# GpSimd pauses before the row scatters: dropping their completion semaphore and running them in fewer places

A Trainium2 kernel in raw Bass, reviewed for correctness before it was run.

## The reference

~~~python
import numpy as np
import jax
import jax.numpy as jnp
def _softmax(x, axis=-1):
    return jax.nn.softmax(x, axis=axis)
def _gelu(x):
    return jax.nn.gelu(x, approximate=True)
def _silu(x):
    return jax.nn.silu(x)
def _sigmoid(x):
    return jax.nn.sigmoid(x)
def _layernorm(x, axis=-1, eps=1e-05):
    m = jnp.mean(x, axis=axis, keepdims=True)
    v = jnp.var(x, axis=axis, keepdims=True)
    return (x - m) / jnp.sqrt(v + eps)
def _scatter_add(tgt, idx, src, axis=0):
    return tgt.at[idx].add(src)
def _segment_sum(src, seg, n):
    return jax.ops.segment_sum(src, seg, n)
kernel_name = 'mk_pixart_resid_d2_seqx_r8_2afe81'
def setup_inputs(seed: int=0):
    np.random.seed(seed)
    _w = jnp.asarray
    def _rec_inputs():
        import jax
        import jax.numpy as jnp
        _rk = jax.random.key(seed)
        x = -0.0002928 + 1 * jax.random.normal(jax.random.fold_in(_rk, 1), (2, 512, 128), jnp.float32)
        _lenS = 512 - jax.random.randint(jax.random.fold_in(_rk, 7), (2,), 0, max(1, 512 // 4) + 1, jnp.int32)
        _lenS2 = 77 - jax.random.randint(jax.random.fold_in(_rk, 8), (2,), 0, max(1, 77 // 4) + 1, jnp.int32)
        _ctx_1024P = jax.random.normal(jax.random.fold_in(_rk, 11), (2, 16, 128), jnp.float32)
        _ctx_1024c = jax.random.dirichlet(jax.random.fold_in(_rk, 511), 0.3 * jnp.ones((16,), jnp.float32), (2, 77))
        _ctx_1024t = jnp.einsum('bsk,bkd->bsd', _ctx_1024c, _ctx_1024P)
        _ctx_1024t = _ctx_1024t * jax.lax.rsqrt(jnp.mean(jnp.square(_ctx_1024t)) + 1e-12) * 0.953939
        ctx_1024 = -1.39393e-06 + 0.999914 * (_ctx_1024t + 0.3 * jax.random.normal(jax.random.fold_in(_rk, 611), (2, 77, 128), jnp.float32))
        condB_tau = jax.random.uniform(jax.random.fold_in(_rk, 12), (2,), jnp.float32, 0.0, 1.23395)
        fside_BxS2_0 = -0.00205293 + 0.99739 * jax.random.normal(jax.random.fold_in(_rk, 13), (2, 77), jnp.float32)
        return (x, ctx_1024, condB_tau, fside_BxS2_0)
    x, ctx_1024, condB_tau, fside_BxS2_0 = _rec_inputs()
    def _L0_xcond_setup():
        import jax, jax.numpy as jnp
        import numpy as np
        B, S, D, H = (2, 256, 128, 16)
        DK = D // H
        def _split_heads(x):
            b, s, _ = x.shape
            return x.reshape(b, s, H, DK).transpose(0, 2, 1, 3)
        key = jax.random.key(seed)
        ks = jax.random.split(key, 14)
        inp = {'query': jax.random.normal(ks[0], (B, S, D), jnp.float32), 'key': jax.random.normal(ks[1], (B, S, D), jnp.float32), 'value': jax.random.normal(ks[2], (B, S, D), jnp.float32), 'tau': jax.random.uniform(ks[3], (B, 1), jnp.float32, 0.5, 1.5), 'delta': jax.random.normal(ks[4], (B, S), jnp.float32)}
        sc = 1.0 / np.sqrt(D)
        for i, name in enumerate(['q', 'k', 'v', 'o']):
            inp[f'W{name}'] = jax.random.normal(ks[5 + 2 * i], (D, D), jnp.float32) * sc
            inp[f'b{name}'] = jax.random.normal(ks[6 + 2 * i], (D,), jnp.float32) * 0.01
        return inp
    _L0_xcond_all = _L0_xcond_setup()
    _L0_xcond_in = {k: v for k, v in _L0_xcond_all.items() if k in ('Wq', 'bq', 'Wk', 'bk', 'Wv', 'bv', 'Wo', 'bo')}
    del _L0_xcond_all
    def _L0_ffn_setup():
        import jax, jax.numpy as jnp
        import numpy as np
        B, S, D, F, E, R = (4, 256, 128, 512, 8, 4)
        key = jax.random.key(seed)
        ks = jax.random.split(key, 8)
        s_in = 1.0 / np.sqrt(D)
        s_ff = 1.0 / np.sqrt(F)
        return {'hidden_states': jax.random.normal(ks[0], (B, S, D), jnp.float32), 'gate_W': jax.random.normal(ks[1], (E, D), jnp.float32) * s_in, 'gate_b': jnp.zeros((E,), jnp.float32), 'wi_W': jax.random.normal(ks[2], (F, D), jnp.float32) * s_in, 'wi_b': jnp.zeros((F,), jnp.float32), 'wo_W': jax.random.normal(ks[3], (D, F), jnp.float32) * s_ff, 'wo_b': jnp.zeros((D,), jnp.float32), 'lora_A': jax.random.normal(ks[4], (E, R, D), jnp.float32) * s_in, 'lora_B': jax.random.normal(ks[5], (E, F, R), jnp.float32) * 0.02}
    _L0_ffn_all = _L0_ffn_setup()
    _L0_ffn_in = {k: v for k, v in _L0_ffn_all.items() if k in ('gate_W', 'gate_b', 'wi_W', 'wi_b', 'wo_W', 'wo_b', 'lora_A', 'lora_B')}
    del _L0_ffn_all
    def _L1_xcond_setup():
        import jax, jax.numpy as jnp
        import numpy as np
        D_MODEL = 128
        N_HEADS = 16
        key = jax.random.key(seed)
        ks = jax.random.split(key, 16)
        B, L, S, D = (4, 256, 256, D_MODEL)
        inp = {'q': jax.random.normal(ks[0], (B, L, D), jnp.float32), 'k': jax.random.normal(ks[1], (B, S, D), jnp.float32), 'v': jax.random.normal(ks[2], (B, S, D), jnp.float32), 'tau': jax.random.uniform(ks[3], (B, 1), jnp.float32, 0.5, 1.5), 'delta': jax.random.normal(ks[4], (B, S), jnp.float32)}
        s = 1.0 / np.sqrt(D)
        inp['Wq'] = jax.random.normal(ks[5], (D, D), jnp.float32) * s
        inp['bq'] = jnp.zeros((D,), jnp.float32)
        inp['Wk'] = jax.random.normal(ks[6], (D, D), jnp.float32) * s
        inp['bk'] = jnp.zeros((D,), jnp.float32)
        inp['Wv'] = jax.random.normal(ks[7], (D, D), jnp.float32) * s
        inp['bv'] = jnp.zeros((D,), jnp.float32)
        inp['Wo'] = jax.random.normal(ks[8], (D, D), jnp.float32) * s
        inp['bo'] = jnp.zeros((D,), jnp.float32)
        return inp
    _L1_xcond_all = _L1_xcond_setup()
    _L1_xcond_in = {k: v for k, v in _L1_xcond_all.items() if k in ('Wq', 'bq', 'Wk', 'bk', 'Wv', 'bv', 'Wo', 'bo')}
    del _L1_xcond_all
    def _L1_ffn_setup():
        import jax, jax.numpy as jnp
        import numpy as np
        B, S, D = (4, 256, 128)
        E, F = (8, 512)
        key = jax.random.key(seed)
        ks = jax.random.split(key, 5)
        x = jax.random.normal(ks[0], (B, S, D), dtype=jnp.float32)
        switch_w = jax.random.normal(ks[1], (D, E), dtype=jnp.float32) * D ** (-0.5)
        switch_b = jnp.zeros((E,), dtype=jnp.float32)
        w1 = jax.random.normal(ks[2], (E, D, F), dtype=jnp.float32) * D ** (-0.5)
        b1 = jnp.zeros((E, F), dtype=jnp.float32)
        w2 = jax.random.normal(ks[3], (E, F, D), dtype=jnp.float32) * F ** (-0.5)
        b2 = jnp.zeros((E, D), dtype=jnp.float32)
        return {'x': x, 'switch_w': switch_w, 'switch_b': switch_b, 'w1': w1, 'b1': b1, 'w2': w2, 'b2': b2}
    _L1_ffn_all = _L1_ffn_setup()
    _L1_ffn_in = {k: v for k, v in _L1_ffn_all.items() if k in ('switch_w', 'switch_b', 'w1', 'b1', 'w2', 'b2')}
    del _L1_ffn_all
    return {'x': x, 'ctx_1024': ctx_1024, 'condB_tau': condB_tau, 'fside_BxS2_0': fside_BxS2_0, 'L0_xcond_Wq': _L0_xcond_in['Wq'], 'L0_xcond_bq': _L0_xcond_in['bq'], 'L0_xcond_Wk': _L0_xcond_in['Wk'], 'L0_xcond_bk': _L0_xcond_in['bk'], 'L0_xcond_Wv': _L0_xcond_in['Wv'], 'L0_xcond_bv': _L0_xcond_in['bv'], 'L0_xcond_Wo': _L0_xcond_in['Wo'], 'L0_xcond_bo': _L0_xcond_in['bo'], 'L0_ffn_gate_W': _L0_ffn_in['gate_W'], 'L0_ffn_gate_b': _L0_ffn_in['gate_b'], 'L0_ffn_wi_W': _L0_ffn_in['wi_W'], 'L0_ffn_wi_b': _L0_ffn_in['wi_b'], 'L0_ffn_wo_W': _L0_ffn_in['wo_W'], 'L0_ffn_wo_b': _L0_ffn_in['wo_b'], 'L0_ffn_lora_A': _L0_ffn_in['lora_A'], 'L0_ffn_lora_B': _L0_ffn_in['lora_B'], 'L1_xcond_Wq': _L1_xcond_in['Wq'], 'L1_xcond_bq': _L1_xcond_in['bq'], 'L1_xcond_Wk': _L1_xcond_in['Wk'], 'L1_xcond_bk': _L1_xcond_in['bk'], 'L1_xcond_Wv': _L1_xcond_in['Wv'], 'L1_xcond_bv': _L1_xcond_in['bv'], 'L1_xcond_Wo': _L1_xcond_in['Wo'], 'L1_xcond_bo': _L1_xcond_in['bo'], 'L1_ffn_switch_w': _L1_ffn_in['switch_w'], 'L1_ffn_switch_b': _L1_ffn_in['switch_b'], 'L1_ffn_w1': _L1_ffn_in['w1'], 'L1_ffn_b1': _L1_ffn_in['b1'], 'L1_ffn_w2': _L1_ffn_in['w2'], 'L1_ffn_b2': _L1_ffn_in['b2']}
def reference(x, ctx_1024, condB_tau, fside_BxS2_0, L0_xcond_Wq, L0_xcond_bq, L0_xcond_Wk, L0_xcond_bk, L0_xcond_Wv, L0_xcond_bv, L0_xcond_Wo, L0_xcond_bo, L0_ffn_gate_W, L0_ffn_gate_b, L0_ffn_wi_W, L0_ffn_wi_b, L0_ffn_wo_W, L0_ffn_wo_b, L0_ffn_lora_A, L0_ffn_lora_B, L1_xcond_Wq, L1_xcond_bq, L1_xcond_Wk, L1_xcond_bk, L1_xcond_Wv, L1_xcond_bv, L1_xcond_Wo, L1_xcond_bo, L1_ffn_switch_w, L1_ffn_switch_b, L1_ffn_w1, L1_ffn_b1, L1_ffn_w2, L1_ffn_b2):
    import jax
    import jax.numpy as jnp
    def _L0_xcond_ref(query, key, value, tau, delta, Wq, bq, Wk, bk, Wv, bv, Wo, bo):
        import jax, jax.numpy as jnp
        import numpy as np
        B, S, D, H = (2, 256, 128, 16)
        DK = D // H
        def _split_heads(x):
            b, s, _ = x.shape
            return x.reshape(b, s, H, DK).transpose(0, 2, 1, 3)
        q = _split_heads(query @ Wq.T + bq)
        k = _split_heads(key @ Wk.T + bk)
        v = _split_heads(value @ Wv.T + bv)
        scores = jnp.einsum('bhqd,bhkd->bhqk', q, k)
        scores = scores * tau[:, :, None, None] + delta[:, None, None, :]
        scores = scores / jnp.sqrt(jnp.asarray(DK, scores.dtype))
        p_attn = jax.nn.softmax(scores, axis=-1)
        x = jnp.einsum('bhqk,bhkd->bhqd', p_attn, v)
        x = x.transpose(0, 2, 1, 3).reshape(query.shape[0], -1, H * DK)
        return x @ Wo.T + bo
    def _L0_ffn_ref(hidden_states, gate_W, gate_b, wi_W, wi_b, wo_W, wo_b, lora_A, lora_B):
        import jax, jax.numpy as jnp
        import numpy as np
        B, S, D, F, E, R = (4, 256, 128, 512, 8, 4)
        x = hidden_states
        logits = jnp.einsum('bsd,ed->bse', x, gate_W) + gate_b
        top1 = jnp.argmax(jax.nn.softmax(logits, axis=-1), axis=-1)
        base = jnp.einsum('bsd,fd->bsf', x, wi_W) + wi_b
        out = jnp.zeros_like(x)
        for i in range(lora_A.shape[0]):
            lora = jnp.einsum('bsr,fr->bsf', jnp.einsum('bsd,rd->bsr', x, lora_A[i]), lora_B[i])
            inter = jax.nn.relu(base + lora)
            expert_out = jnp.einsum('bsf,df->bsd', inter, wo_W) + wo_b
            mask = (top1 == i).astype(x.dtype)[..., None]
            out = out + mask * expert_out
        return out
    def _L1_xcond_ref(q, k, v, tau, delta, Wq, bq, Wk, bk, Wv, bv, Wo, bo):
        import jax, jax.numpy as jnp
        import numpy as np
        D_MODEL = 128
        N_HEADS = 16
        B, L, D = q.shape
        S = k.shape[1]
        H = N_HEADS
        E = D // H
        qh = (q @ Wq.T + bq).reshape(B, L, H, E)
        kh = (k @ Wk.T + bk).reshape(B, S, H, E)
        vh = (v @ Wv.T + bv).reshape(B, S, H, E)
        scale = 1.0 / np.sqrt(E).astype(np.float32)
        scores = jnp.einsum('blhe,bshe->bhls', qh, kh)
        scores = scores * tau[:, None, None, :] + delta[:, None, None, :]
        a = jax.nn.softmax(scale * scores, axis=-1)
        out = jnp.einsum('bhls,bshd->blhd', a, vh).reshape(B, L, D)
        return out @ Wo.T + bo
    def _L1_ffn_ref(x, switch_w, switch_b, w1, b1, w2, b2):
        import jax, jax.numpy as jnp
        import numpy as np
        B, S, D = (4, 256, 128)
        E, F = (8, 512)
        b, s, d = x.shape
        t = x.reshape(-1, d)
        logits = t @ switch_w + switch_b
        route_prob = jax.nn.softmax(logits, axis=-1)
        route_prob_max = jnp.max(route_prob, axis=-1)
        routes = jnp.argmax(route_prob, axis=-1)
        out = jnp.zeros_like(t)
        n_experts = w1.shape[0]
        for e in range(n_experts):
            h = jax.nn.gelu(t @ w1[e] + b1[e])
            y = h @ w2[e] + b2[e]
            mask = (routes == e)[:, None]
            out = jnp.where(mask, y, out)
        out = out * route_prob_max[:, None]
        return out.reshape(b, s, d)
    x = x + _L0_xcond_ref(_layernorm(x, axis=-1), ctx_1024, ctx_1024, condB_tau[:, None], fside_BxS2_0, L0_xcond_Wq, L0_xcond_bq, L0_xcond_Wk, L0_xcond_bk, L0_xcond_Wv, L0_xcond_bv, L0_xcond_Wo, L0_xcond_bo)
    x = x + _L0_ffn_ref(_layernorm(x, axis=-1), L0_ffn_gate_W, L0_ffn_gate_b, L0_ffn_wi_W, L0_ffn_wi_b, L0_ffn_wo_W, L0_ffn_wo_b, L0_ffn_lora_A, L0_ffn_lora_B)
    x = x + _L1_xcond_ref(_layernorm(x, axis=-1), ctx_1024, ctx_1024, condB_tau[:, None], fside_BxS2_0, L1_xcond_Wq, L1_xcond_bq, L1_xcond_Wk, L1_xcond_bk, L1_xcond_Wv, L1_xcond_bv, L1_xcond_Wo, L1_xcond_bo)
    x = x + _L1_ffn_ref(_layernorm(x, axis=-1), L1_ffn_switch_w, L1_ffn_switch_b, L1_ffn_w1, L1_ffn_b1, L1_ffn_w2, L1_ffn_b2)
    return x
_drawn_inputs = setup_inputs
def setup_inputs(seed=0):
    import zlib
    import numpy as np
    out = dict(_drawn_inputs(seed))
    spreads = {'L0_ffn_gate_b': (0.0, 0.8),
     'L0_ffn_wi_b': (0.0, 0.1),
     'L0_ffn_wo_b': (0.0, 0.1),
     'L1_xcond_bq': (0.0, 0.545),
     'L1_xcond_bk': (0.0, 2.0),
     'L1_xcond_bv': (0.0, 0.1),
     'L1_xcond_bo': (0.0, 0.1),
     'L1_ffn_switch_b': (0.0, 0.28),
     'L1_ffn_b1': (0.0, 0.364),
     'L1_ffn_b2': (0.0, 0.1)}
    factors = {'L0_xcond_bq': 29.482, 'L0_xcond_bk': 64.0, 'L0_xcond_bv': 4.025, 'L0_xcond_bo': 3.399}
    for name, (base, spread) in spreads.items():
        noise = np.random.default_rng([zlib.crc32(name.encode()), seed]).standard_normal(out[name].shape)
        drawn = base * np.exp(spread * noise) if base else spread * noise
        out[name] = jnp.asarray(drawn.astype(out[name].dtype))
    for name, factor in factors.items():
        out[name] = (out[name] * factor).astype(out[name].dtype)
    return out
~~~

## The kernel before

This version passed the check below.

Parts that the change does not touch are left out, as marked.

~~~python
from contextlib import ExitStack
import numpy as np
import concourse.bass as bass
from concourse import mybir
F32 = mybir.dt.float32
F32R = mybir.dt.float32r
BF16 = mybir.dt.bfloat16
I32 = mybir.dt.int32
ALU = mybir.AluOpType
ACT = mybir.ActivationFunctionType
AX = mybir.AxisListType
B = 2
S = 512
D = 128
NQ = S // 128
KEYS = 77
H = 16
DK = D // H
G = 4
HG = H // G
GK = HG * KEYS
HALF = 8
NT = 5
STARTS = [0, 123, 246, 370, 493]
WIDTHS = [123, 123, 124, 123, 123]
TW = 124
GP = 370
PAD = GP - GK
QR = 3 * 32
ONES = QR
KR = QR + 2 + HG
VC = DK + 1
VW = 128
E = 8
R = 4
F = 512
NF = F // 128
EPS = 1e-5
TILES = B * NQ
NSB = NQ + E - 1
NS = B * NSB
RW = 2 * D + 4
R_P, R_ID = 2 * D, 2 * D + 1
LOADS = [(0, 1), (1, 3), (3, 6), (6, NSB)]
NBANK = 4
WARM = 13
BRIDGE_Q, BRIDGE_X = 14, 14
FILL = 3
FILL_N = 160
NHB = 3
NWC = 3
SPARE = HALF * (DK + 1) * 3 + VW
RS8 = 1.0 / float(np.sqrt(np.float32(DK)))
A_K, A_BK = 0, G * QR
A_Q = A_BK + G
A_V, A_O = A_Q + 2 * D, A_Q + 3 * D
A_BQ = A_O + D
A_BV = A_BQ + G
A_N = A_BV + 1
C_ID = 0
C_VM = C_ID + 128
C_KM = C_VM + NT * HALF
C_EW = C_KM + HG
C_TAIL = C_EW + E
C_THR = C_TAIL + 4 * TILES
C_LOW = C_THR + NQ
C_T = C_LOW + E * E
C_TRI = C_T + NSB
C_N = C_TRI + 128
S_DEL, S_TAU, S_SEL = 0, B * KEYS, B * KEYS + B
S_N = S_SEL + 3
R_BO0, R_WOB, R_BO1, R_GB, R_SB = 0, D, 2 * D, 3 * D, 3 * D + E
R_N = R_SB + E
W_GA, W_WI, W_WO = 0, E + E * R, E + E * R + F
W_WIB = W_WO + NF * D
W_N = W_WIB + NF
# ... lines 77 to 91 left out
        sc/1/0/6:8 q/1/1/0:2 sc/1/0/8:10 max/1/1/0 pv/1/0/6 max/1/1/1 pv/1/0/7 max/1/1/2:8 pv/1/0/8 max/1/1/8:10
        mt/1/1/0 pv/1/0/9 sc/1/1/0 on/1/0 max/1/1/10 sc/1/1/1 max/1/1/11:13 sc/1/1/2 max/1/1/13 sc/1/1/3 max/1/1/14
        pv/1/1/0 max/1/1/15 ot/1/0 mt/1/1/1 wo/1/0 pv/1/1/1 ln/3/0 sc/1/1/4:6 pv/1/1/2:4 sc/1/1/6 xn/3/0 pv/1/1/4
        xt/3/0 pv/1/1/5 route/0 sc/1/1/7 pv/1/1/6 prob/0 sc/1/1/8 rank/0 pv/1/1/7 sc/1/1/9 pv/1/1/8:10 on/1/1 tiles/0
        ot/1/1 wo/1/1 ln/3/1 xn/3/1 moe/-1 xt/3/1 moe/0 route/1 moe/1 prob/1 rank/1 tiles/1
    """
    steps = []
    for entry in table.split():
        entry, _, end = entry.partition(":")
        kind, *index = entry.split("/")
        index = [int(i) for i in index]
        steps.append((kind, *index))
        for i in range(index[-1] + 1, int(end)) if end else ():
            steps.append((kind, *index[:-1], i))
    return steps + [("moe", t) for t in range(2, NS + 2)]
def order(steps):
    counts, nth = {}, {}
    for s in steps:
        kind = "x" if s[0] in ("wo", "out") else s[0]
        nth[s] = counts[kind] = counts.get(kind, -1) + 1
        if s[0] == "ln" and s[1] < 3:
            nth["act_ln", s[1], s[2]] = counts["act_ln"] = counts.get("act_ln", -1) + 1
    return nth
def banks(steps):
    uses, times, turn, rotation = {}, [0] * NBANK, 0, NBANK
    for s in steps:
        kind = s[0]
        if kind == "moe":
            rotation = 2
        keys = []
        if kind == "kp":
            keys = [(*s, 0), (*s, 1)]
        elif kind in ("max", "q", "xt", "vp", "mt", "ot", "wo", "gate", "ut", "hid", "out", "route", "rank"):
            keys = [s]
        for k in keys:
            i = turn % rotation
            uses[k] = (i, times[i])
            times[i] += 1
            turn += 1
    return uses
def spare_acc(steps):
    free, last = set(), 0
    for s in steps:
        if s[0] == "pv":
            last = s[3]
        elif s[0] == "warm" and last < 2 * NT - 1:
            free.add(s)
    return free
def build(nc, x, ctx3, att0, att1, consts, small, rows, ffn0w, loraB, sw, w1, b1, w2, b2, empty, out):
    steps = schedule()
    use = banks(steps)
    nth = order(steps)
    free_acc = spare_acc(steps)
    before = {}
    for i in range(NBANK):
        mine = [k for k in use if use[k][0] == i]
        before.update(zip(mine[1:], mine))
    stages = ExitStack()
    with stages:
        def sb(name, shape, dt=F32):
            return stages.enter_context(nc.sbuf_tensor(name, shape, dt))
        def sem(name):
            return stages.enter_context(nc.semaphore(name))
        X = sb("X", [128, B, NQ, D])
        CTX = sb("CTX", [128, B, 3 * KEYS])
        ATT = [sb(f"ATT{l}", [128, A_N]) for l in range(2)]
        CON = sb("CON", [128, C_N])
        ROWS = sb("ROWS", [128, R_N])
        SMALL = sb("SMALL", [128, S_N])
        W0 = sb("W0", [128, W_N])
        LB = sb("LB", [128, F])
        SW = sb("SW", [128, E])
        W1 = sb("W1", [128, E * F])
        B1 = sb("B1", [128, E * NF])
        W2 = sb("W2", [128, E * NF * D])
        B2 = sb("B2", [128, E * D])
        stats = sb("stats", [128, B, NQ, 6])
        mean_var = sb("mean_var", [128, B, NQ, 2])
        logvar = sb("logvar", [128, B, NQ])
        rstd = sb("rstd", [128, B, NQ])
        var_eps = sb("var_eps", [128, B, NQ])
        mhalf = sb("mhalf", [128, NQ])
        eps = sb("eps", [128, 1])
        pause = sb("pause", [128, 320])
        idle = sb("idle", [128, S], BF16)
        XN = sb("XN", [128, B, NQ, D])
        XNT = sb("XNT", [128, B, S])
        tau8 = sb("tau8", [128, B])
        dscaled = sb("dscaled", [128, B * KEYS])
        dhigh = sb("dhigh", [128, B * KEYS], F32R)
        dlow = sb("dlow", [128, B * KEYS])
        Kf = sb("Kf", [QR, G, B, KEYS])
        Ks = sb("Ks", [KR, G, B, KEYS], F32R)
        KG = sb("KG", [KR, B, G, GP], F32R)
        VP = sb("VP", [TW, 2, B, NT, 2, VW])
        QG = sb("QG", [KR, B, G, S], F32R)
        MR = sb("MR", [128, B, NQ, G, 32])
        NP = 3
        P = sb("P", [TW, NP, S])
        rden = sb("rden", [128, B, NQ, H])
        ON = sb("ON", [128, B, NQ, D])
        OT = sb("OT", [128, B, S])
        lg = sb("lg", [128, B, NQ, E])
        lmax = sb("lmax", [128, B, NQ])
        eq = sb("eq", [128, B, NQ, E])
        first = sb("first", [128, B, NQ])
        hot = sb("hot", [128, B, NQ, E])
        U3 = sb("U3", [128, B, NQ, QR])
        U = sb("U", [QR, B, S], F32R)
        LS = sb("LS", [QR, F], F32R)
        HT = sb("HT", [128, B, NF, S])
        ROW = sb("ROW", [128, TILES, RW])
        hotb = sb("hotb", [128, TILES, E], BF16)
        trib = sb("trib", [128, 128], BF16)
        onesb = sb("onesb", [128, 128], BF16)
        above = sb("above", [128, E, NQ])
        tiles_of = sb("tiles_of", [128, E])
        lower = sb("lower", [128, E, E])
        first_tile = sb("first_tile", [128, E])
        end_tile = sb("end_tile", [128, E])
        place = sb("place", [128, NQ, E])
        slot_f = sb("slot_f", [128, NQ])
        slot = sb("slot", [128, TILES], I32)
        past = sb("past", [1, NSB, E])
        tile_f = sb("tile_f", [1, NSB])
        tile_e = sb("tile_e", [1, NS], I32)
        XS = sb("XS", [128, NS, RW])
        XST = sb("XST", [128, 2, 128])
        spare = HT[:, :, :, :].rearrange("p b k n -> p (b k) n")
        W1C, HG1 = spare[:, 0:NWC], spare[:, NWC:NWC + NHB]
        token = sb("token", [128, NS], I32)
        slots = nc.dram_tensor("slots", (NS * 128, RW), F32).ap()
        ex = sb("ex", [128, B, NQ, E])
        esum = sb("esum", [128, B, NQ])
        scores = [stages.enter_context(nc.psum_tensor(f"scores{i}", [128, 512], F32)) for i in range(2)]
        acc = [stages.enter_context(nc.psum_tensor(f"acc{i}", [128, 512], F32)) for i in range(2)]
        shared = [stages.enter_context(nc.psum_tensor(f"shared{i}", [128, 512], F32)) for i in range(NBANK)]
        in_x = [sem(f"in_x{b}") for b in range(B)]
        in_ctx, in_con, in_small, in_w0, in_lb = sem("in_ctx"), sem("in_con"), sem("in_small"), sem("in_w0"), sem("in_lb")
        ones_row = sem("ones_row")
        in_wk = sem("in_wk")
        in_att = [sem(f"in_att{l}") for l in range(2)]
        in_moe, in_rows = sem("in_moe"), sem("in_rows")
        in_w1 = [sem(f"in_w1_{e}") for e in range(E)]
        in_w2 = [sem(f"in_w2_{e}") for e in range(E)]
        idle_ready = sem("idle_ready")
        zeroed = sem("zeroed")
        delta_part = sem("delta_part")
        delta_ready = sem("delta_ready")
        ones_col = sem("ones_col")
        pre_added = sem("pre_added")
        k_high = sem("k_high")
        kg_dve = sem("kg_dve")
        kg_pool = sem("kg_pool")
        full = [sem(f"full{i}") for i in range(NBANK)]
        stats_ready = sem("stats_ready")
        rstd_ready = sem("rstd_ready")
        var_ready = sem("var_ready")
        rstd3_ready = sem("rstd3_ready")
        powers = sem("powers")
        rested = sem("rested")
        act_chain = sem("act_chain")
        dve_chain = sem("dve_chain")
        xn_ready = sem("xn_ready")
        xnt_ready = sem("xnt_ready")
        k_biased = sem("k_biased")
        k_split = sem("k_split")
        tau_ready = sem("tau_ready")
        v_ready = sem("v_ready")
        qh_ready = sem("qh_ready")
        ql_ready = sem("ql_ready")
        m_act = sem("m_act")
        m_dve = sem("m_dve")
        max_read = sem("max_read")
        scores_ready = sem("scores_ready")
        probs_ready = sem("probs_ready")
        probs_used = sem("probs_used")
        on_ready = sem("on_ready")
        ot_ready = sem("ot_ready")
        x_ready = sem("x_ready")
        u3_ready = sem("u3_ready")
        u_ready = sem("u_ready")
        lb_ready = sem("lb_ready")
        hid_act = sem("hid_act")
        hid_dve = sem("hid_dve")
        lg_ready = sem("lg_ready")
        ex_ready = sem("ex_ready")
        preset = sem("preset")
        rows_set = sem("rows_set")
        hot_ready = sem("hot_ready")
        binary = sem("binary")
        p_ready = sem("p_ready")
        slot_ready = sem("slot_ready")
        tile_ready = sem("tile_ready")
        rows_sent = [sem(f"rows_sent{b}") for b in range(B)]
        slots_in = [[sem(f"slots_in{b}_{i}") for i in range(len(LOADS))] for b in range(B)]
        xst_full = sem("xst_full")
        xst_ready = sem("xst_ready")
        w1_ready = sem("w1_ready")
        hidden_full = sem("hidden_full")
        gelu_ready = sem("gelu_ready")
        y_full = sem("y_full")
        based = sem("based")
        z_ready = sem("z_ready")
        stored = sem("stored")
        ident = CON[:, C_ID:C_ID + 128]
        hidden = scores
        def bank(key):
            return shared[use[key][0]]
        def xst_ps(t):
            return shared[2 + t % 2][:, 0:128]
        def masked_k(b, odd):
            off = PAD * odd
            o = KG[:, b, odd::2, off:off + GK].rearrange("p g (h k) -> p g h k", h=HG)
            k4 = Ks[:, odd::2, b].bitcast(F32).unsqueeze(2).to_broadcast([KR, G // 2, HG, KEYS])
            m4 = CON[0:KR, C_KM:C_KM + HG].unsqueeze(1).unsqueeze(3).to_broadcast([KR, G // 2, HG, KEYS])
            return o, k4, m4
        def k_of(key, g):
            cols = slice((g % 2) * B * KEYS, (g % 2 + 1) * B * KEYS)
            return bank(key)[0:QR, cols].rearrange("p (b k) -> p b k", b=B)
        def reader(key):
            kind = key[0]
            if kind == "kp":
                return k_biased, G * key[1] + 2 * (key[2] + 1)
            if kind == "q":
                return ql_ready, 2 * (nth[key] + 1)
            if kind == "mt":
                return [(m_act, nth[key] + 1), (m_dve, nth[key] + 1)]
            if kind == "gate":
                return u3_ready, 3 * (nth[key] + 1)
            if kind == "hid":
                return (hid_dve if key[2] % 2 else hid_act), 2 * key[1] + key[2] // 2 + 1
            by = {"xt": xnt_ready, "vp": v_ready, "ot": ot_ready, "route": lg_ready, "rank": slot_ready,
                  "max": max_read,
                  "ut": u_ready, "wo": x_ready, "out": x_ready}
            return by[kind], nth[key] + 1
        def first_key(s):
            return (*s, 0) if s[0] == "kp" else s
        def read(eng, key):
            i, n = use[key]
            eng.wait_ge(full[i], n + 1)
        block = stages.enter_context(nc.Block())
        @block.sync
        def _(sp):
            xv = x.rearrange("(b t p) d -> b p t d", b=B, p=128)
            sp.dma_start(X[:, 0], xv[0]).then_inc(in_x[0], 16)
            sp.dma_start(ATT[0][:, 0:A_Q], att0[:, 0:A_Q]).then_inc(in_wk, 16)
            sp.dma_start(ATT[0][:, A_Q:], att0[:, A_Q:]).then_inc(in_att[0], 16)
            sp.dma_start(X[:, 1], xv[1]).then_inc(in_x[1], 16)
            sp.dma_start(ROWS[:, :], rows.partition_broadcast(128)).then_inc(in_rows, 16)
            sp.dma_start(W0[:, :], ffn0w).then_inc(in_w0, 16)
            for i in range(3):
                sp.dma_start(LB[32 * i:32 * i + 32, :], loraB).then_inc(in_lb, 16)
            sp.dma_start(ATT[1][:, :], att1).then_inc(in_att[1], 16)
            sp.dma_start(SW[:, :], sw).then_inc(in_moe, 16)
            sp.dma_start(B1[:, :], b1).then_inc(in_moe, 16)
            sp.dma_start(B2[:, :], b2.partition_broadcast(128)).then_inc(in_moe, 16)
            for e in range(E):
                sp.dma_start(W1[:, e * F:(e + 1) * F], w1[:, e]).then_inc(in_w1[e], 16)
                sp.dma_start(W2[:, e * NF * D:(e + 1) * NF * D], w2[:, e]).then_inc(in_w2[e], 16)
            sv = slots.rearrange("(t p) w -> p t w", p=128)
            flat = "(p t) w -> p (t w)"
            sp.dma_start(slots.rearrange(flat, p=128), empty.rearrange(flat, p=128)).then_inc(preset, 16)
            for b in range(B):
                sp.wait_ge(rows_sent[b], 16 * NQ)
                for i, (t0, t1) in enumerate(LOADS):
                    t0, t1 = b * NSB + t0, b * NSB + t1
                    sp.dma_start(XS[:, t0:t1], sv[:, t0:t1]).then_inc(slots_in[b][i], 16)
        @block.gpsimd
        def _(pool):
            counts = {}
            def finish(ins, signal):
                counts[signal.name] = counts.get(signal.name, 0) + 1
                ins.then_inc(signal, 1)
                pool.wait_ge(signal, counts[signal.name])
            finish(pool.memset(eps[:, :], EPS), zeroed)
            finish(pool.memset(KG[:, :, 0::2, GK:GP].bitcast(F32), 0.0), zeroed)
            finish(pool.memset(KG[:, :, 1::2, 0:PAD].bitcast(F32), 0.0), zeroed)
            finish(pool.memset(MR[:, :, :, :, :], 0.0), zeroed)
            finish(pool.memset(MR[:, :, :, :, 0:2], 1.0), zeroed)
            finish(pool.memset(VP[:, :, :, :, :, HALF * VC:], 0.0), zeroed)
            pool.wait_ge(in_small, 16)
            finish(pool.tensor_scalar(tau8[:, :], SMALL[:, S_TAU:S_TAU + B], RS8, None, ALU.mult), tau_ready)
            r = slice(ONES, KR)
            sel = [SMALL[r, S_SEL + i:S_SEL + i + 1] for i in range(3)]
            finish(pool.tensor_scalar(dscaled[r, :], SMALL[r, S_DEL:S_DEL + B * KEYS], RS8, None, ALU.mult), delta_part)
            finish(pool.tensor_copy(dhigh[r, :], dscaled[r, :]), delta_part)
            finish(pool.tensor_tensor(dlow[r, :], dscaled[r, :], dhigh[r, :].bitcast(F32), ALU.subtract), delta_part)
            finish(pool.tensor_scalar(dscaled[r, :], dlow[r, :], sel[1], sel[2], ALU.mult, ALU.subtract), delta_part)
            finish(pool.tensor_scalar(dlow[r, :], dhigh[r, :].bitcast(F32), sel[0], None, ALU.mult), delta_part)
            low = dlow[r, :].unsqueeze(1).to_broadcast([KR - ONES, G, B * KEYS])
            rest = dscaled[r, :].unsqueeze(1).to_broadcast([KR - ONES, G, B * KEYS])
            finish(pool.tensor_tensor(Ks[r].rearrange("p g b k -> p g (b k)"), low, rest, ALU.add), delta_ready)
            pool.wait_ge(in_con, 16)
            vm = CON[0:TW, C_VM:C_VM + NT * HALF].rearrange("p (j h) -> p j h", j=NT)
            def ones_columns(l, b):
                for half in range(2):
                    o = VP[:, l, b, :, half, 0:HALF * VC].rearrange("p j (h c) -> p j h c", c=VC)[:, :, :, DK]
                    finish(pool.tensor_copy(o, vm), ones_col)
            def moe_constants():
                tail = CON[:, C_TAIL:C_TAIL + 4 * TILES].rearrange("p (t c) -> p t c", c=4)
                finish(pool.tensor_copy(ROW[:, :, 2 * D:RW], tail), rows_set)
                finish(pool.tensor_copy(trib[:, :], CON[:, C_TRI:C_TRI + 128]), binary)
                finish(pool.memset(onesb[:, :], 1.0), binary)
            finish(pool.memset(mhalf[:, :], -0.5), powers)
            def rest():
                finish(pool.memset(pause[:, :], 0.0), rested)
            for s in steps:
                if s[0] == "ln" and s[1] == 3:
                    b = s[2]
                    pool.wait_ge(var_ready, b + 1)
                    pool.tensor_tensor(rstd[:, b], var_eps[:, b], mhalf[:, :], ALU.pow).then_inc(rstd3_ready, 1)
                if s[0] == "one":
                    ones_columns(s[1], s[2])
                if s == ("km", 1, 0):
                    moe_constants()
                if s[0] == "km" and s != ("km", 0, 0):
                    _, l, b = s
                    pool.wait_ge(k_split, B * l + b + 1)
                    pool.wait_ge(delta_ready, 1)
                    if l == 1:
                        pool.wait_ge(scores_ready, 2 * NT * (b + 1))
                    for odd in (0, 1):
                        finish(pool.tensor_tensor(*masked_k(b, odd), ALU.mult), kg_pool)
                elif s[0] == "pre":
                    _, st, b = s
                    c = (R_BO0, R_WOB, R_BO1)[st]
                    if nth[s] == 0:
                        pool.wait_ge(in_rows, 16)
                    pool.wait_ge(xn_ready, (nth["xn", st, b] + 1) * NQ)
                    row = ROWS[:, c:c + D].unsqueeze(1).to_broadcast([128, NQ, D])
                    finish(pool.tensor_tensor(X[:, b], X[:, b], row, ALU.add), pre_added)
                elif s[0] == "rank":
                    b = s[1]
                    pool.wait_ge(preset, 16)
                    pool.wait_ge(slot_ready, b + 1)
                    pool.wait_ge(p_ready, b + 1)
                    for i in range(b * NQ, (b + 1) * NQ):
                        rest()
                        pool.indirect_dma_start(slots, bass.IndirectOffsetOnAxis(ap=slot[:, i:i + 1], axis=0), ROW[:, i], None,
                                                bounds_check=NS * 128 - 1, oob_is_err=False).then_inc(rows_sent[b], 16)
                elif s[0] == "moe" and s[1] >= 2:
                    t = s[1] - 2
                    rest()
                    pool.wait_ge(z_ready, t + 1)
                    pool.indirect_dma_start(out, bass.IndirectOffsetOnAxis(ap=token[:, t:t + 1], axis=0), XS[:, t, 0:D], None,
                                            bounds_check=B * S - 1, oob_is_err=False).then_inc(stored, 16)
            pool.wait_ge(stored, 16 * NS)
        @block.scalar
        def _(act):
            act.dma_start(SMALL[:, :], small).then_inc(in_small, 16)
            act.dma_start(CTX[:, :, :], ctx3).then_inc(in_ctx, 16)
            act.dma_start(CON[:, :], consts).then_inc(in_con, 16)
            act.preload_act_table_set("natural_log_exp_and_others")
            chain = 0
            expert = {}
            def rows_of_ones(b):
                one = idle[ONES:ONES + 2, :].unsqueeze(1).to_broadcast([2, G, S])
                act.activation(QG[ONES:ONES + 2, b], one, ACT.Identity).then_inc(ones_row, 1)
            act.wait_ge(idle_ready, 1)
            rows_of_ones(0)
            act.wait_ge(zeroed, 1)
            for s in steps:
                kind = s[0]
                if kind == "ln":
                    _, st, b = s
                    if st == 3:
                        continue
                    act.wait_ge(stats_ready, (nth[s] + 1) * NQ)
                    act.activation(logvar[:, b], mean_var[:, b, :, 1], ACT.Ln, bias=eps[:, :]).then_inc(act_chain, 1)
                    chain += 1
                    act.wait_ge(act_chain, chain)
                    act.activation(rstd[:, b], logvar[:, b], ACT.Exp, scale=-0.5).then_inc(rstd_ready, 1)
                elif kind == "xt":
                    _, st, b = s
                    read(act, s)
                    act.activation(XNT[:, b], bank(s)[:, :], ACT.Identity).then_inc(xnt_ready, 1)
                elif kind == "kp":
                    l = s[1]
                    if l == 1:
                        act.wait_ge(in_att[l], 16)
                        act.wait_ge(k_split, B)
                        for g in range(G):
                            key = (*s, g // 2)
                            read(act, key)
                            act.activation(Kf[:, g], k_of(key, g), ACT.Identity,
                                           bias=ATT[l][0:QR, A_BK + g:A_BK + g + 1]).then_inc(k_biased, 1)
                elif kind == "ks":
                    l = s[1]
                    act.wait_ge(tau_ready, 1)
                    act.wait_ge(k_biased, G * (l + 1))
                    if l == 1:
                        act.wait_ge(kg_dve, 2)
                        act.wait_ge(kg_pool, 2)
                    for b in range(B):
                        act.activation(Ks[0:QR, :, b], Kf[:, :, b], ACT.Identity, scale=tau8[0:QR, b:b + 1]).then_inc(k_high, 1)
                elif kind == "q":
                    _, l, b, pair = s
                    read(act, s)
                    for odd in (0, 1):
                        g, r = 2 * pair + odd, slice(64 * odd, 64 * odd + 64)
                        act.activation(QG[0:64, b, g], bank(s)[r, :], ACT.Identity,
                                       bias=ATT[l][r, A_BQ + g:A_BQ + g + 1]).then_inc(qh_ready, 1)
                    if s == ("q", 0, 0, 1):
                        rows_of_ones(1)
                elif kind == "mt":
                    _, l, b, half = s
                    read(act, s)
                    act.activation(QG[ONES:KR, b, 2 * half], bank(s)[0:KR - ONES, :], ACT.Identity).then_inc(m_act, 1)
                elif kind == "sc":
                    _, l, b, t = s
                    n = (2 * l + b) * 2 * NT + t
                    w = WIDTHS[t % NT]
                    act.wait_ge(scores_ready, n + 1)
                    if n >= NP:
                        act.wait_ge(probs_used, n - NP + 1)
                    act.activation(P[0:w, n % NP], scores[n % 2][0:w, :], ACT.Exp).then_inc(probs_ready, 1)
                    if n == 2 * B * 2 * NT - 1:
                        act.preload_act_table_set("gelu_apprx_tanh_and_others")
                elif kind == "ot":
                    _, l, b = s
                    read(act, s)
                    act.activation(OT[:, b], bank(s)[:, :], ACT.Identity, bias=ATT[l][:, A_BV:A_BV + 1]).then_inc(ot_ready, 1)
                elif kind == "hid":
                    _, b, k = s
                    if k % 2 == 0:
                        read(act, s)
                        act.activation(HT[:, b, k], bank(s)[:, :], ACT.Relu,
                                       bias=W0[:, W_WIB + k:W_WIB + k + 1]).then_inc(hid_act, 1)
                elif kind == "route":
                    b = s[1]
                    act.wait_ge(lg_ready, b + 1)
                    if b == 0:
                        act.activation(ex[:, b], lg[:, b], ACT.Exp).then_inc(ex_ready, 1)
                    else:
                        act.activation(ex[:, b], lg[:, b], ACT.Tanh, scale=0.5).then_inc(ex_ready, 1)
                elif kind == "moe":
                    t = s[1]
                    if t == -1:
                        act.wait_ge(x_ready, nth["out", 1] + 1)
                        act.wait_ge(in_moe, 48)
                    if t + 1 < NS:
                        n = t + 1
                        act.wait_ge(tile_ready, n // NSB + 1)
                        expert[n] = act.value_load(tile_e[0:1, n:n + 1], min_val=0, max_val=E - 1)
                        if n >= 2:
                            act.wait_ge(hidden_full, n - 1)
                        act.wait_ge(xst_full, n + 1)
                        act.activation(XST[:, n % 2], xst_ps(n), ACT.Identity).then_inc(xst_ready, 1)
                    if 0 <= t < NS:
                        act.wait_ge(hidden_full, t + 1)
                        if t >= NHB:
                            act.wait_ge(y_full, t - NHB + 1)
                        for k in range(NF):
                            c = slice(128 * k, 128 * (k + 1))
                            ins = act.activation(HG1[:, t % NHB, c], hidden[t % 2][:, c], ACT.Gelu_apprx_tanh,
                                                 bias=B1[:, bass.ds(expert[t] * NF + k, 1)])
                        ins.then_inc(gelu_ready, 1)
        @block.vector
        def _(dve):
            chain = [0]
            def link(ins):
                chain[0] += 1
                ins.then_inc(dve_chain, 1)
                dve.wait_ge(dve_chain, chain[0])
            expert = {}
            dve.memset(idle[:, :], 1.0).then_inc(idle_ready, 1)
            for s in steps:
                kind = s[0]
                if kind == "ln":
                    _, st, b = s
                    if st == 0:
                        dve.wait_ge(in_x[b], 16)
                    stream = [ROW[:, b * NQ + t, 0:D] if st == 3 else X[:, b, t] for t in range(NQ)]
                    for t in range(NQ):
                        ins = dve.bn_stats(stats[:, b, t], stream[t])
                    link(ins)
                    for t in range(NQ):
                        dve.bn_aggr(mean_var[:, b, t], stats[:, b, t]).then_inc(stats_ready, 1)
                    if st == 3:
                        dve.wait_ge(stats_ready, (nth[s] + 1) * NQ)
                        dve.tensor_scalar(var_eps[:, b], mean_var[:, b, :, 1], EPS, None, ALU.add).then_inc(var_ready, 1)
                elif kind == "xn":
                    _, st, b = s
                    n = nth["ln", st, b]
                    dve.wait_ge(stats_ready, (n + 1) * NQ)
                    if st == 3:
                        dve.wait_ge(rstd3_ready, b + 1)
                    else:
                        dve.wait_ge(rstd_ready, nth["act_ln", st, b] + 1)
                    stream = [ROW[:, b * NQ + t, 0:D] if st == 3 else X[:, b, t] for t in range(NQ)]
                    for t in range(NQ):
                        xn = ROW[:, b * NQ + t, D:2 * D] if st == 3 else XN[:, b, t]
                        dve.tensor_scalar(xn, stream[t], mean_var[:, b, t, 0:1], rstd[:, b, t:t + 1],
                                          ALU.subtract, ALU.mult).then_inc(xn_ready, 1)
                elif kind == "kp":
                    l = s[1]
                    if l == 0:
                        dve.wait_ge(in_wk, 16)
                        for g in range(G):
                            key = (*s, g // 2)
                            read(dve, key)
                            dve.tensor_scalar(Kf[:, g], k_of(key, g), ATT[l][0:QR, A_BK + g:A_BK + g + 1], None,
                                              ALU.add).then_inc(k_biased, 1)
# ... lines 596 to 714 left out
                elif kind == "rank":
# ... lines 716 to 728 left out
                    link(dve.tensor_reduce(slot_f[:, :], place[:, :, :], AX.X, ALU.add))
                    dve.tensor_scalar(slot[:, b * NQ:(b + 1) * NQ], slot_f[:, :], float(b * NSB * 128), None,
                                      ALU.add).then_inc(slot_ready, 1)
                elif kind == "tiles":
                    b = s[1]
                    link(dve.tensor_tensor(end_tile[0:1, :], first_tile[0:1, :], tiles_of[0:1, :], ALU.add))
                    no = CON[0:1, C_T:C_T + NSB].unsqueeze(2).to_broadcast([1, NSB, E])
                    link(dve.tensor_tensor(past[:, :, :], no, end_tile[0:1, :].unsqueeze(1).to_broadcast([1, NSB, E]), ALU.is_ge))
                    link(dve.tensor_reduce(tile_f[:, :], past[:, :, :], AX.X, ALU.add))
                    dve.tensor_scalar(tile_e[:, b * NSB:(b + 1) * NSB], tile_f[:, :], float(E - 1), None, ALU.min).then_inc(tile_ready, 1)
                elif kind == "moe":
                    t = s[1]
# ... lines 741 to 744 left out
                    for n in (0, 1) if t == -1 else (t + 2,) if t + 2 < NS else ():
                        dve.wait_ge(tile_ready, n // NSB + 1)
                        expert[n] = dve.value_load(tile_e[0:1, n:n + 1], min_val=0, max_val=E - 1)
                        if n >= NWC:
                            dve.wait_ge(hidden_full, n - NWC + 1)
                        dve.tensor_copy(W1C[:, n % NWC], W1[:, bass.ds(expert[n] * F, F)]).then_inc(w1_ready, 1)
                    if 0 <= t - 1 < NS:
                        n = t - 1
                        for i, (t0, t1) in enumerate(LOADS):
                            if n % NSB == t0:
                                dve.wait_ge(slots_in[n // NSB][i], 16)
                                dve.tensor_copy(token[:, n:n + t1 - t0], XS[:, n:n + t1 - t0, R_ID])
                        dve.scalar_tensor_tensor(XS[:, n, 0:D], B2[:, bass.ds(expert[n] * D, D)], XS[:, n, R_P:R_P + 1],
# ... lines 758 to 765 left out
        def _(pe):
# ... lines 767 to 779 left out
            for i, s in enumerate(steps):
# ... lines 781 to 961 left out
                elif kind == "moe":
# ... lines 963 to 971 left out
                    if t + 1 < NS:
                        n = t + 1
                        pe.wait_ge(tile_ready, n // NSB + 1)
                        expert[n] = pe.value_load(tile_e[0:1, n:n + 1], min_val=0, max_val=E - 1)
                        for i, (t0, t1) in enumerate(LOADS):
                            if n % NSB == t0:
                                pe.wait_ge(slots_in[n // NSB][i], 16)
                        if n >= 2:
                            pe.wait_ge(xst_ready, n - 1)
# ... lines 981 to 1001 left out
_INS = ["x", "ctx3", "att0", "att1", "consts", "small", "rows", "ffn0w", "loraB", "sw", "w1", "b1", "w2", "b2", "empty"]
def constants():
# ... lines 1004 to 1015 left out
    for t in range(TILES):
        c[:, C_TAIL + 4 * t + 1] = 128 * t + p
    c[:, C_T:C_T + NSB] = np.arange(NSB)
    c[:, C_THR:C_THR + NQ] = 128 * np.arange(NQ)
    c[:, C_LOW:C_LOW + E * E] = np.tri(E, E, -1).reshape(-1)
# ... lines 1021 to 1034 left out
def kernel(**inputs):
# ... lines 1036 to 1077 left out
    for name in _INS:
        v = np.ascontiguousarray(arrays[name])
        feeds[f"in_{name}"] = v
        args.append(nc.dram_tensor(f"in_{name}", v.shape, mybir.dt.from_np(v.dtype), kind="ExternalInput").ap())
    out = nc.dram_tensor("out", (B * S, D), F32, kind="ExternalOutput").ap()
# ... lines 1083 to 1086 left out
~~~

## The change

The Pool queue fills a scratch tile, `pause`, as a short delay before each indirect DMA that scatters rows to `slots` or to `out`. The change drops the `rested` semaphore and its wait, so a pause becomes a bare memset in the Pool queue. It keeps the pause only where it is thought useful: before the row scatters of batch 1 and before the output scatters of the first `NSB` tiles. The aim is less time on the Pool queue in the routing and expert phase, with the data path unchanged.

~~~diff
--- before.py
+++ after.py
@@ -248,9 +248,8 @@
         rstd_ready = sem("rstd_ready")
         var_ready = sem("var_ready")
         rstd3_ready = sem("rstd3_ready")
         powers = sem("powers")
-        rested = sem("rested")
         act_chain = sem("act_chain")
         dve_chain = sem("dve_chain")
         xn_ready = sem("xn_ready")
         xnt_ready = sem("xnt_ready")
@@ -394,9 +393,9 @@
                 finish(pool.tensor_copy(trib[:, :], CON[:, C_TRI:C_TRI + 128]), binary)
                 finish(pool.memset(onesb[:, :], 1.0), binary)
             finish(pool.memset(mhalf[:, :], -0.5), powers)
             def rest():
-                finish(pool.memset(pause[:, :], 0.0), rested)
+                pool.memset(pause[:, :], 0.0)
             for s in steps:
                 if s[0] == "ln" and s[1] == 3:
                     b = s[2]
                     pool.wait_ge(var_ready, b + 1)
@@ -426,14 +425,16 @@
                     pool.wait_ge(preset, 16)
                     pool.wait_ge(slot_ready, b + 1)
                     pool.wait_ge(p_ready, b + 1)
                     for i in range(b * NQ, (b + 1) * NQ):
-                        rest()
+                        if b == 1:
+                            rest()
                         pool.indirect_dma_start(slots, bass.IndirectOffsetOnAxis(ap=slot[:, i:i + 1], axis=0), ROW[:, i], None,
                                                 bounds_check=NS * 128 - 1, oob_is_err=False).then_inc(rows_sent[b], 16)
                 elif s[0] == "moe" and s[1] >= 2:
                     t = s[1] - 2
-                    rest()
+                    if t < NSB:
+                        rest()
                     pool.wait_ge(z_ready, t + 1)
                     pool.indirect_dma_start(out, bass.IndirectOffsetOnAxis(ap=token[:, t:t + 1], axis=0), XS[:, t, 0:D], None,
                                             bounds_check=B * S - 1, oob_is_err=False).then_inc(stored, 16)
             pool.wait_ge(stored, 16 * NS)
~~~

## The check

The check is the build for the chip, then a run in the instruction-level simulator with its race detector on. The run must end, and the outputs must be finite and agree with the reference within bounds. The ways it can end:

A. it passes
B. a data race: two accesses to the same memory (SBUF, PSUM or DRAM) that nothing orders, a PSUM bank conflict among them
C. a semaphore race: a wait that different increments can meet, or an increment or clear that is not ordered with a wait and can change what the wait sees
D. deadlock or hang: instructions wait on each other for ever, whether the build finds the cycle, the simulator stops, or the run times out
E. NaN or inf turns up in an output or on the way
F. wrong values: finite, but they differ from the reference by more than the check allows
G. a read of memory that was never written or still holds another tile's data, or an access out of bounds
H. the build refuses the kernel: no space, an operand or instruction that the hardware rules do not allow, or a check of the builder such as low-precision accumulation
I. the chip stops the program with an error

## The review, before the run

**Dataflow around the scatters.** The scatter to `slots` reads `slot[:, i:i + 1]` and `ROW[:, i]`. It still stands behind `preset`, `slot_ready` and `p_ready`, all of which remain. The `ROW` tail is written by Pool in `moe_constants`, and those writes still go through `finish(..., rows_set)`. Nothing in the code shown writes a batch's `ROW` after its ranks. Safe.

The scatter to `out` reads `token[:, t:t + 1]` and `XS[:, t, 0:D]` behind `pool.wait_ge(z_ready, t + 1)`. The pause stood before that wait and gave no ordering that the DMA needs. Safe.

**Semaphore counts.**
- `rows_sent[b]` gets 4 × 16 = 64 per batch against `sp.wait_ge(rows_sent[b], 16 * NQ)`, which is 64.
- `stored` gets 16 for each of `NS` = 22 tiles against `16 * NS` = 352.
- Both waits ask for the full total, so no partial mix of DMA increments can meet them.
- `rested` had only the Pool wait inside `finish`. Its declaration, increment and wait all go together, so no wait is left without an increment.

**Order that the old wait gave by accident.** The only other Pool compute instruction shown without `finish` is the `pow` into `rstd[:, b]`. DVE reads it behind `rstd3_ready`, and Pool does not read it again. Dropping the pauses for batch 0 and for t ≥ 11 removes delay only. Writes to `slots` and `out` were already unfenced against each other in the version that passed.

**Numerics, shapes, space.** `pause` is never read, its shape is unchanged, and one semaphore is freed. NaN, wrong values and a build refusal have no path from these lines.

**The `pause` buffer itself.** This is the one buffer whose ordering changes. Before, `finish(pool.memset(pause[:, :], 0.0), rested)` made each memset complete before Pool went on. Now `pool.memset(pause[:, :], 0.0)` carries no increment, and the same 128 × 320 floats are written again and again.

In `rank` for b = 1 the Pool stream is memset, DMA, memset, DMA, memset, DMA, memset, DMA with no wait between. That is four whole-tile writes to the same bytes. The DMAs only increment `rows_sent[1]`, on which Pool never waits.

Then come the `moe` tiles 0 to 10. The first of these memsets follows the last one of `rank` directly. Later ones are separated by `z_ready` waits, but here the DVE signal does not prove that a Pool memset completed. Together this makes 15 writes with no completion edge between any two.

On silicon this is harmless: each Q7 core writes zeros to its own 16 partitions, in its own order, and nobody reads them. The Trainium skill's GPSIMD Engine Reference says that consecutive Pool instructions are not a barrier between the cores. Its stated hazard, however, is a read of another core's partitions, not a rewrite by the same core.

The open question is whether the race detector takes program order on Pool as ordering two writes. The kernel gives no example that it does. Apart from that `pow`, every Pool compute instruction shown is wrapped in `finish`, including the two overlapping memsets of `MR`. DVE and ACT do leave instructions unsignalled, such as the first three `bn_stats` and the first three Gelu activations. Those write disjoint slices, so they show in-order completion but not tolerance of unsynchronised overlapping writes. `link` shows that same-engine hazards are taken seriously here.

The place that deserves the least trust is `rest()` in the batch 1 `rank` loop, where the second memset rewrites `pause` while nothing shows that the first has finished. If in-order writes of one engine count as ordered, the version passes.

Chances: A 42, B 52, C 2, D 1, E 0.5, F 1, G 0.5, H 0.5, I 0.5.

Forecast: B

## The result

The version failed with a data race.

~~~text
RaceCondition: Single-core race (core 0)
WRITE(pause) without proper synchronization with prior op WRITE(pause) which is Pool instruction #49, but this WRITE is only synchronized with Pool instructions through #48.
Prior Instruction I-207 :  PL Memset wait:S[p_ready]>=2 out=[dt.float32@pause_set:[[320, 128], [1, 320]]] mode=Const constant=0 
Current Instruction I-211 :  PL Memset out=[dt.float32@pause_set:[[320, 128], [1, 320]]] mode=Const constant=0 
~~~

## The repair

A later version passed the same check. Against the failing version:

~~~diff
--- before.py
+++ after.py
@@ -243,18 +243,19 @@
         k_high = sem("k_high")
         kg_dve = sem("kg_dve")
         kg_pool = sem("kg_pool")
         full = [sem(f"full{i}") for i in range(NBANK)]
         stats_ready = sem("stats_ready")
         rstd_ready = sem("rstd_ready")
         var_ready = sem("var_ready")
         rstd3_ready = sem("rstd3_ready")
         powers = sem("powers")
+        rested = sem("rested")
         act_chain = sem("act_chain")
         dve_chain = sem("dve_chain")
         xn_ready = sem("xn_ready")
         xnt_ready = sem("xnt_ready")
         k_biased = sem("k_biased")
         k_split = sem("k_split")
         tau_ready = sem("tau_ready")
         v_ready = sem("v_ready")
         qh_ready = sem("qh_ready")
@@ -388,19 +389,19 @@
                     o = VP[:, l, b, :, half, 0:HALF * VC].rearrange("p j (h c) -> p j h c", c=VC)[:, :, :, DK]
                     finish(pool.tensor_copy(o, vm), ones_col)
             def moe_constants():
                 tail = CON[:, C_TAIL:C_TAIL + 4 * TILES].rearrange("p (t c) -> p t c", c=4)
                 finish(pool.tensor_copy(ROW[:, :, 2 * D:RW], tail), rows_set)
                 finish(pool.tensor_copy(trib[:, :], CON[:, C_TRI:C_TRI + 128]), binary)
                 finish(pool.memset(onesb[:, :], 1.0), binary)
             finish(pool.memset(mhalf[:, :], -0.5), powers)
             def rest():
-                pool.memset(pause[:, :], 0.0)
+                finish(pool.memset(pause[:, :], 0.0), rested)
             for s in steps:
                 if s[0] == "ln" and s[1] == 3:
                     b = s[2]
                     pool.wait_ge(var_ready, b + 1)
                     pool.tensor_tensor(rstd[:, b], var_eps[:, b], mhalf[:, :], ALU.pow).then_inc(rstd3_ready, 1)
                 if s[0] == "one":
                     ones_columns(s[1], s[2])
                 if s == ("km", 1, 0):
                     moe_constants()
~~~

## Which parts matter

Each of these was run through the same check:

- only the part of the repair at lines 252 to 252 (from `act_chain = sem("act_chain")`) of the failing version: failed with a data race, as before

## Why

**The fault.** The change turned `finish(pool.memset(pause[:, :], 0.0), rested)` into a bare `pool.memset(pause[:, :], 0.0)`. `finish` does two things: it puts `ins.then_inc(signal, 1)` on the instruction, then makes Pool wait until that count has arrived. Without it the memset has no increment, so no wait can refer to its completion directly. `rest()` always writes the whole of `pause`, so each call overwrites the bytes of the call before.

**How the message comes about.** After the change `rest()` first runs in `rank` for b = 1, because batch 0 is skipped by `if b == 1:`. Just before it stands `pool.wait_ge(p_ready, b + 1)`, which is a wait for 2. The prior instruction, I-207, is a Pool memset of `pause` with `wait:S[p_ready]>=2`, so it is the memset of the first trip, i = 4.

The current instruction, I-211, is a memset of the same bytes and carries no wait. In code order the next memset is that of trip i = 5. Only the indirect DMA of trip i = 4 stands between the two, and that DMA increments `rows_sent[1]`, on which Pool never waits. The number 211 is matched to trip i = 5 by this order; the message prints no trip.

The tool numbers the prior write Pool instruction #49 and says that the current one is synchronized with Pool only through #48. The shortfall is therefore exactly the unsignalled memset. A plausible source of the #48 is the `pow` of `("ln", 3, 1)`, the last Pool compute instruction before `rank` 1. Its `rstd3_ready` goes to DVE, and DVE answers with `slot_ready`. The message does not confirm that match.

Both accesses are writes by one engine in one queue. The detector still asks for a completion edge between them and does not take issue order as one.

**The repair.** The line that removes the race is `finish(pool.memset(pause[:, :], 0.0), rested)`. The increment comes with the memset's completion, and Pool waits for the running count, 1 to 15: four calls in `rank` 1 and eleven for tiles 0 to 10. Every later write to `pause` is then ordered after every earlier one. This is a real ordering, not a way of hiding the access from the detector.

The declaration `rested = sem("rested")` is needed only because that line names it. The run with the declaration alone, at line 252 of the failing version, failed with the same data race. The `finish` line alone was not run; with no declaration the name would be undefined.

`if b == 1:` and `if t < NSB:` are not touched by the repair. The passing version keeps both, so running the pauses in fewer places was not the fault.

**Not settled.** The message reports one pair. The memsets before the `out` scatters have the same form and would be expected to be reported next, but no run shows that. Giving each call its own slice of a larger `pause` would also avoid the overlap (not run). No run shows what the lost wait did to the length of the pause.

## On a chip

Probably only the checker objects. Every one of these writes stores the same zeros and no printed line reads `pause`; by the Trainium skill's GPSIMD Engine Reference each Q7 core serves its own 16 partitions and begins the next instruction after its share of the last, so the same core rewrites the same bytes in order. No chip run is shown.

## The review in hindsight

The forecast was right, and it named the exact place: "the second memset rewrites `pause` while nothing shows that the first has finished".

The deciding step was to treat `pause` as a buffer with a writer even though nobody reads it, and then to ask whether the printed code gives an example of two overlapping Pool writes that program order alone separates. It found none: "Apart from that `pow`, every Pool compute instruction shown is wrapped in `finish`, including the two overlapping memsets of `MR`." It also kept the unsignalled `bn_stats` and Gelu instructions apart as disjoint writes, so they could not serve as evidence that overlap is tolerated.

The remaining doubt, whether the detector takes program order on Pool as ordering two writes, could not be closed from the printed code. The `MR` pair pointed the right way, and the tool's wording "only synchronized with Pool instructions through #48" settles it.

## What to carry to other kernels

When a completion semaphore or its wait is removed, list every buffer the instruction writes and look for the next read of or write to the same bytes, even on the same engine; a later write counts even if nobody reads them. Look also for later writes to the buffers it reads. This check demands a completion edge between two overlapping writes in one Pool queue; issue order did not satisfy it. Declaring the semaphore again changes nothing: the increment on the instruction and the wait are what order the accesses.
